# Reordering of the per-round work on the Pool, Scalar, Vector and Tensor engines in the pipelined main loop

A Trainium2 kernel in raw Bass, reviewed for correctness before it was run.

## The reference

~~~python
import numpy as np
import jax
import jax.numpy as jnp
def _softmax(x, axis=-1):
    return jax.nn.softmax(x, axis=axis)
def _gelu(x):
    return jax.nn.gelu(x, approximate=True)
def _silu(x):
    return jax.nn.silu(x)
def _sigmoid(x):
    return jax.nn.sigmoid(x)
def _layernorm(x, axis=-1, eps=1e-05):
    m = jnp.mean(x, axis=axis, keepdims=True)
    v = jnp.var(x, axis=axis, keepdims=True)
    return (x - m) / jnp.sqrt(v + eps)
def _scatter_add(tgt, idx, src, axis=0):
    return tgt.at[idx].add(src)
def _segment_sum(src, seg, n):
    return jax.ops.segment_sum(src, seg, n)
kernel_name = 'mk_adj_ffn_d2_adj_r2_054f98'
def setup_inputs(seed: int=0):
    np.random.seed(seed)
    _w = jnp.asarray
    def _rec_inputs():
        import jax
        import jax.numpy as jnp
        _gk = jax.random.key(seed)
        x = 7.22e-05 + 1 * jax.random.normal(jax.random.fold_in(_gk, 1), (64, 128, 128), jnp.float32)
        _a = jax.random.bernoulli(jax.random.fold_in(_gk, 2), 0.125, (64, 128, 128))
        _a = jnp.logical_or(_a, jnp.swapaxes(_a, -1, -2))
        _a = jnp.logical_or(_a, jnp.eye(128, dtype=bool))
        adj = _a.astype(jnp.int32)
        return (x, adj)
    x, adj = _rec_inputs()
    def _L0_gnn_setup():
        import jax, jax.numpy as jnp
        import numpy as np
        NEG_INF = -1000000000.0
        LEAKY_ALPHA = 0.2
        key = jax.random.key(seed)
        k1, k2, k3, k4 = jax.random.split(key, 4)
        B, N, Din, Dout = (16, 1024, 128, 128)
        h = jax.random.normal(k1, (B, N, Din), dtype=jnp.float32)
        adj = jax.random.randint(k2, (B, N, N), 0, 2, dtype=jnp.int32)
        W = jax.random.normal(k3, (Din, Dout), dtype=jnp.float32) * (1.0 / np.sqrt(Din))
        a = jax.random.normal(k4, (2 * Dout,), dtype=jnp.float32) * (1.0 / np.sqrt(2 * Dout))
        return {'h': h, 'adj': adj, 'W': W, 'a': a}
    _L0_gnn_all = _L0_gnn_setup()
    _L0_gnn_in = {k: v for k, v in _L0_gnn_all.items() if k in ('W', 'a')}
    del _L0_gnn_all
    def _L0_ffn_setup():
        import jax, jax.numpy as jnp
        import numpy as np
        E, D, H, TOP_K = (6, 128, 128, 2)
        ROUTER_H = D // 2
        key = jax.random.key(seed)
        ks = jax.random.split(key, 12)
        s = 1.0 / np.sqrt(D)
        sh = 1.0 / np.sqrt(H)
        sr = 1.0 / np.sqrt(ROUTER_H)
        return {'features': jax.random.normal(ks[0], (8, 2048, D), dtype=jnp.float32), 'router_w1': jax.random.uniform(ks[1], (D, ROUTER_H), jnp.float32, -s, s), 'router_b1': jnp.zeros((ROUTER_H,), jnp.float32), 'router_w2': jax.random.uniform(ks[2], (ROUTER_H, E), jnp.float32, -sr, sr), 'router_b2': jnp.zeros((E,), jnp.float32), 'expert_w1': jax.random.uniform(ks[3], (E, D, H), jnp.float32, -s, s), 'expert_b1': jnp.zeros((E, H), jnp.float32), 'expert_w2': jax.random.uniform(ks[4], (E, H, H), jnp.float32, -sh, sh), 'expert_b2': jnp.zeros((E, H), jnp.float32), 'expert_w3': jax.random.uniform(ks[5], (E, H, D), jnp.float32, -sh, sh), 'expert_b3': jnp.zeros((E, D), jnp.float32)}
    _L0_ffn_all = _L0_ffn_setup()
    _L0_ffn_in = {k: v for k, v in _L0_ffn_all.items() if k in ('router_w1', 'router_b1', 'router_w2', 'router_b2', 'expert_w1', 'expert_b1', 'expert_w2', 'expert_b2', 'expert_w3', 'expert_b3')}
    del _L0_ffn_all
    def _L1_gnn_setup():
        import jax, jax.numpy as jnp
        import numpy as np
        NEG_BIG = -9000000000000000.0
        key = jax.random.key(seed)
        k1, k2, k3, k4 = jax.random.split(key, 4)
        B, N, FIN, FOUT = (8, 1024, 128, 128)
        inp = jax.random.normal(k1, (B, N, FIN), dtype=jnp.float32)
        adj = jax.random.randint(k2, (B, N, N), 0, 2, dtype=jnp.int32)
        W = jax.random.normal(k3, (FIN, FOUT), dtype=jnp.float32) * (1.414 / np.sqrt(FIN))
        a = jax.random.normal(k4, (2 * FOUT, 1), dtype=jnp.float32) * 0.1
        return {'input': inp, 'adj': adj, 'W': W, 'a': a}
    _L1_gnn_all = _L1_gnn_setup()
    _L1_gnn_in = {k: v for k, v in _L1_gnn_all.items() if k in ('W', 'a')}
    del _L1_gnn_all
    def _L1_ffn_setup():
        import math
        import jax, jax.numpy as jnp
        import numpy as np
        CAPACITY_FACTOR = 1.25
        TOP_K = 2
        LN_EPS = 1e-05
        def _layer_norm(x, gamma, beta):
            mu = jnp.mean(x, axis=-1, keepdims=True)
            var = jnp.var(x, axis=-1, keepdims=True)
            return (x - mu) * jax.lax.rsqrt(var + LN_EPS) * gamma + beta
        key = jax.random.key(seed)
        ks = jax.random.split(key, 4)
        B, S, D, F, E = (8, 2048, 128, 256, 8)
        x = jax.random.normal(ks[0], (B, S, D), dtype=jnp.float32)
        Wr = jax.random.normal(ks[1], (D, E), dtype=jnp.float32) / np.sqrt(D)
        br = jnp.zeros((E,), jnp.float32)
        W1 = jax.random.normal(ks[2], (E, D, F), dtype=jnp.float32) / np.sqrt(D)
        b1 = jnp.zeros((E, F), jnp.float32)
        W2 = jax.random.normal(ks[3], (E, F, D), dtype=jnp.float32) / np.sqrt(F)
        b2 = jnp.zeros((E, D), jnp.float32)
        gamma = jnp.ones((D,), jnp.float32)
        beta = jnp.zeros((D,), jnp.float32)
        return {'x': x, 'Wr': Wr, 'br': br, 'W1': W1, 'b1': b1, 'W2': W2, 'b2': b2, 'gamma': gamma, 'beta': beta}
    _L1_ffn_all = _L1_ffn_setup()
    _L1_ffn_in = {k: v for k, v in _L1_ffn_all.items() if k in ('Wr', 'br', 'W1', 'b1', 'W2', 'b2', 'gamma', 'beta')}
    del _L1_ffn_all
    return {'x': x, 'adj': adj, 'L0_gnn_W': _L0_gnn_in['W'], 'L0_gnn_a': _L0_gnn_in['a'], 'L0_ffn_router_w1': _L0_ffn_in['router_w1'], 'L0_ffn_router_b1': _L0_ffn_in['router_b1'], 'L0_ffn_router_w2': _L0_ffn_in['router_w2'], 'L0_ffn_router_b2': _L0_ffn_in['router_b2'], 'L0_ffn_expert_w1': _L0_ffn_in['expert_w1'], 'L0_ffn_expert_b1': _L0_ffn_in['expert_b1'], 'L0_ffn_expert_w2': _L0_ffn_in['expert_w2'], 'L0_ffn_expert_b2': _L0_ffn_in['expert_b2'], 'L0_ffn_expert_w3': _L0_ffn_in['expert_w3'], 'L0_ffn_expert_b3': _L0_ffn_in['expert_b3'], 'L1_gnn_W': _L1_gnn_in['W'], 'L1_gnn_a': _L1_gnn_in['a'], 'L1_ffn_Wr': _L1_ffn_in['Wr'], 'L1_ffn_br': _L1_ffn_in['br'], 'L1_ffn_W1': _L1_ffn_in['W1'], 'L1_ffn_b1': _L1_ffn_in['b1'], 'L1_ffn_W2': _L1_ffn_in['W2'], 'L1_ffn_b2': _L1_ffn_in['b2'], 'L1_ffn_gamma': _L1_ffn_in['gamma'], 'L1_ffn_beta': _L1_ffn_in['beta']}
def reference(x, adj, L0_gnn_W, L0_gnn_a, L0_ffn_router_w1, L0_ffn_router_b1, L0_ffn_router_w2, L0_ffn_router_b2, L0_ffn_expert_w1, L0_ffn_expert_b1, L0_ffn_expert_w2, L0_ffn_expert_b2, L0_ffn_expert_w3, L0_ffn_expert_b3, L1_gnn_W, L1_gnn_a, L1_ffn_Wr, L1_ffn_br, L1_ffn_W1, L1_ffn_b1, L1_ffn_W2, L1_ffn_b2, L1_ffn_gamma, L1_ffn_beta):
    import jax
    import jax.numpy as jnp
    def _L0_gnn_ref(h, adj, W, a):
        import jax, jax.numpy as jnp
        import numpy as np
        NEG_INF = -1000000000.0
        LEAKY_ALPHA = 0.2
        Wh = jnp.einsum('bnd,de->bne', h, W)
        Dout = Wh.shape[-1]
        a1, a2 = (a[:Dout], a[Dout:])
        f_i = Wh @ a1
        f_j = Wh @ a2
        e = f_i[:, :, None] + f_j[:, None, :]
        e = jax.nn.leaky_relu(e, negative_slope=LEAKY_ALPHA)
        e = jnp.where(adj > 0, e, NEG_INF)
        alpha = jax.nn.softmax(e, axis=-1)
        out = jnp.einsum('bij,bjd->bid', alpha, Wh)
        return jax.nn.elu(out)
    def _L0_ffn_ref(features, router_w1, router_b1, router_w2, router_b2, expert_w1, expert_b1, expert_w2, expert_b2, expert_w3, expert_b3):
        import jax, jax.numpy as jnp
        import numpy as np
        E, D, H, TOP_K = (6, 128, 128, 2)
        ROUTER_H = D // 2
        rh = jax.nn.relu(features @ router_w1 + router_b1)
        expert_logits = jax.nn.softmax(rh @ router_w2 + router_b2, axis=-1)
        top_w, top_i = jax.lax.top_k(expert_logits, TOP_K)
        routing_weights = jax.nn.softmax(top_w, axis=-1)
        h1 = jax.nn.relu(jnp.einsum('bsd,edh->bseh', features, expert_w1) + expert_b1)
        h2 = jax.nn.relu(jnp.einsum('bseh,ehf->bsef', h1, expert_w2) + expert_b2)
        expert_out = jnp.einsum('bsef,efo->bseo', h2, expert_w3) + expert_b3
        sel = jnp.take_along_axis(expert_out, top_i[:, :, :, None], axis=2)
        combined = jnp.sum(sel * routing_weights[..., None], axis=2)
        return combined
    def _L1_gnn_ref(input, adj, W, a):
        import jax, jax.numpy as jnp
        import numpy as np
        NEG_BIG = -9000000000000000.0
        alpha = 0.2
        h = jnp.matmul(input, W)
        F = h.shape[-1]
        a1, a2 = (a[:F, 0], a[F:, 0])
        s1 = jnp.einsum('bnf,f->bn', h, a1)
        s2 = jnp.einsum('bnf,f->bn', h, a2)
        e = s1[:, :, None] + s2[:, None, :]
        e = jax.nn.leaky_relu(e, negative_slope=alpha)
        e = jnp.where(adj > 0, e, NEG_BIG)
        attention = jax.nn.softmax(e, axis=2)
        h_prime = jnp.matmul(attention, h)
        return jax.nn.elu(h_prime)
    def _L1_ffn_ref(x, Wr, br, W1, b1, W2, b2, gamma, beta):
        import math
        import jax, jax.numpy as jnp
        import numpy as np
        CAPACITY_FACTOR = 1.25
        TOP_K = 2
        LN_EPS = 1e-05
        def _layer_norm(x, gamma, beta):
            mu = jnp.mean(x, axis=-1, keepdims=True)
            var = jnp.var(x, axis=-1, keepdims=True)
            return (x - mu) * jax.lax.rsqrt(var + LN_EPS) * gamma + beta
        B, S, D = x.shape
        E = Wr.shape[1]
        N = B * S
        K = TOP_K
        logits = jnp.mean(x, axis=1) @ Wr + br
        routing_weights = jax.nn.softmax(logits, axis=-1)
        capacity = float(math.ceil(N * CAPACITY_FACTOR / E))
        expected_loads = routing_weights.sum(axis=0) * (N / B)
        scale = jnp.where(expected_loads > capacity, capacity / expected_loads, 1.0)
        routing_weights = jax.nn.softmax(routing_weights * scale, axis=-1)
        rw_tok = jnp.broadcast_to(routing_weights[:, None, :], (B, S, E)).reshape(N, E)
        top_w, top_i = jax.lax.top_k(rw_tok, K)
        top_w = jax.nn.softmax(top_w, axis=-1)
        xf = x.reshape(N, D)
        h = jax.nn.gelu(jnp.einsum('nd,edf->enf', xf, W1) + b1[:, None, :], approximate=False)
        y = jnp.einsum('enf,efd->end', h, W2) + b2[:, None, :]
        w_dense = jnp.zeros((N, E), x.dtype).at[jnp.arange(N)[:, None], top_i].add(top_w)
        out = jnp.einsum('ne,end->nd', w_dense, y).reshape(B, S, D)
        out = _layer_norm(out + x, gamma, beta)
        return out
    x = x + _L0_gnn_ref(_layernorm(x, axis=-1), adj, L0_gnn_W, L0_gnn_a)
    x = x + _L0_ffn_ref(_layernorm(x, axis=-1), L0_ffn_router_w1, L0_ffn_router_b1, L0_ffn_router_w2, L0_ffn_router_b2, L0_ffn_expert_w1, L0_ffn_expert_b1, L0_ffn_expert_w2, L0_ffn_expert_b2, L0_ffn_expert_w3, L0_ffn_expert_b3)
    x = x + _L1_gnn_ref(_layernorm(x, axis=-1), adj, L1_gnn_W, L1_gnn_a)
    x = x + _L1_ffn_ref(_layernorm(x, axis=-1), L1_ffn_Wr, L1_ffn_br, L1_ffn_W1, L1_ffn_b1, L1_ffn_W2, L1_ffn_b2, L1_ffn_gamma, L1_ffn_beta)
    return x
_drawn_inputs = setup_inputs
def setup_inputs(seed=0):
    import zlib
    import numpy as np
    out = dict(_drawn_inputs(seed))
    spreads = {'L0_ffn_router_b1': (0.0, 0.1),
     'L0_ffn_router_b2': (0.0, 0.1),
     'L0_ffn_expert_b1': (0.0, 0.1),
     'L0_ffn_expert_b2': (0.0, 0.1),
     'L0_ffn_expert_b3': (0.0, 0.1),
     'L1_ffn_br': (0.0, 0.1),
     'L1_ffn_b1': (0.0, 0.371),
     'L1_ffn_b2': (0.0, 0.1),
     'L1_ffn_gamma': (1.0, 0.2),
     'L1_ffn_beta': (0.0, 0.1)}
    factors = {}
    for name, (base, spread) in spreads.items():
        noise = np.random.default_rng([zlib.crc32(name.encode()), seed]).standard_normal(out[name].shape)
        drawn = base * np.exp(spread * noise) if base else spread * noise
        out[name] = jnp.asarray(drawn.astype(out[name].dtype))
    for name, factor in factors.items():
        out[name] = (out[name] * factor).astype(out[name].dtype)
    return out
~~~

## The kernel before

This version passed the check below.

Parts that the change does not touch are left out, as marked.

~~~python
import concourse.bass as bass
from concourse import mybir
F32 = mybir.dt.float32
F32R = mybir.dt.float32r
BF16 = mybir.dt.bfloat16
I32 = mybir.dt.int32
U32 = mybir.dt.uint32
ALU = mybir.AluOpType
ACT = mybir.ActivationFunctionType
AX = mybir.AxisListType.X
P = 128
NG = 64
GG = 4
N = NG // GG
GW = GG * P
E0 = 6
RH = 64
E1 = 8
FF = 256
FC = FF // P
SLOPE = 0.2
EPS = 1e-5
MASKED = -5.0e9
LIFT = 2.0 ** 120
JUST_BELOW = -1e-30
CAPACITY = float(-(-NG * P * 5 // (4 * E1)))
SLOTS = 6
ROUTE = 18
KW = 9 * E0
LEAD = {"norm0": 3, "attn0": 2, "route": 1, "experts": 0, "attn1": -1, "pool": -2}
# ... lines 31 to 41 left out
def norm_stage(nc, name):
    st = {}
    st["stats"] = nc.alloc_sbuf_tensor(name + "_stats", [P, GG, 6], F32)
    st["turn"] = nc.alloc_sbuf_tensor(name + "_turn", [P, 1], F32)
    st["mv"] = nc.alloc_sbuf_tensor(name + "_mean_var", [P, GG, 2], F32)
    st["vare"] = nc.alloc_sbuf_tensor(name + "_var_eps", [P, GG], F32)
    st["rstd"] = nc.alloc_sbuf_tensor(name + "_rstd", [P, GG], F32)
    st["stats_ready"] = nc.alloc_semaphore(name + "_stats_ready")
    st["var_ready"] = nc.alloc_semaphore(name + "_var_ready")
    st["vare_ready"] = nc.alloc_semaphore(name + "_vare_ready")
    st["shift"] = nc.alloc_sbuf_tensor(name + "_shift", [P, GG], F32)
    st["shift0"] = nc.alloc_sbuf_tensor(name + "_shift0", [P, GG], F32)
    st["rstd_ready"] = nc.alloc_semaphore(name + "_rstd_ready")
    st["shift_step"] = nc.alloc_semaphore(name + "_shift_step")
    st["xn_ready"] = nc.alloc_semaphore(name + "_xn_ready")
    return st
def norm_measure(st, v, src, g):
# ... lines 59 to 66 left out
    last.then_inc(st["var_ready"], 1)
def norm_root(st, p, eps, minus_half, g):
    p.wait_ge(st["var_ready"], g + 1)
    p.tensor_tensor(st["vare"][:, :], st["mv"][:, :, 1], eps[:, :], ALU.add).then_inc(st["vare_ready"], 1)
    p.wait_ge(st["vare_ready"], g + 1)
    need(p, st["xn_ready"], g)
    p.tensor_tensor(st["rstd"][:, :], st["vare"][:, :], minus_half[:, :], ALU.pow).then_inc(st["rstd_ready"], 1)
def norm_shift(st, p, minus_one, g):
    p.wait_ge(st["rstd_ready"], g + 1)
    p.tensor_tensor(st["shift0"][:, :], st["mv"][:, :, 0], st["rstd"][:, :], ALU.mult).then_inc(st["shift_step"], 1)
    p.wait_ge(st["shift_step"], 2 * g + 1)
    p.tensor_tensor(st["shift"][:, :], st["shift0"][:, :], minus_one[:, :], ALU.mult)\
        .then_inc(st["shift_step"], 1)
def norm_apply_act(st, a, dst, src, g):
    a.wait_ge(st["shift_step"], 2 * g + 2)
    for t in range(GG):
# ... lines 83 to 91 left out
def attn_stage(nc, name, bank):
    st = {}
    def sb(what, cols=GW, dt=F32):
        return nc.alloc_sbuf_tensor(name + "_" + what, [P, cols], dt)
    def sem(what):
        return nc.alloc_semaphore(name + "_" + what)
# ... lines 98 to 136 left out
def attn_pe_transpose_xn(st, pe, ident, g):
    pe.wait_ge(st["norm"]["xn_ready"], g + 1)
    need(pe, st["y_ready"], g)
    for t in range(GG):
        last = pe.transpose(st["bank"][:, t * P:(t + 1) * P], st["xn"][:, t * P:(t + 1) * P], ident[:, :])
    last.then_inc(st["xnT_done"], 1)
def attn_pe_project(st, pe, g):
    pe.wait_ge(st["xnT_ready"], g + 1)
# ... lines 145 to 163 left out
def attn_pe_aggregate(st, pe, g):
# ... lines 165 to 168 left out
    last.then_inc(st["agg_done"], 1)
def attn_act_xnT(st, a, g):
    a.wait_ge(st["xnT_done"], g + 1)
    need(a, st["z_done"], g)
    a.activation(st["xnT"][:, :], st["bank"][:, :], ACT.Copy).then_inc(st["xnT_ready"], 1)
def attn_act_wh(st, a, g):
    a.wait_ge(st["wh_done"], g + 1)
    need(a, st["agg_done"], g)
    a.activation(st["wh"][:, :], st["bank"][:, :], ACT.Copy).then_inc(st["wh_ready"], 1)
def attn_act_z(st, a, g):
    a.wait_ge(st["z_done"], g + 1)
    need(a, st["elu_ready"], g)
    a.activation(st["z"][:, :], st["bank"][:, :], ACT.Copy).then_inc(st["z_ready"], 1)
def attn_act_exp(st, a, g):
    a.wait_ge(st["lk_ready"], g + 1)
    a.wait_ge(st["nm_ready"], g + 1)
# ... lines 185 to 189 left out
    last.then_inc(st["pr_ready"], 1)
def attn_act_prT(st, a, g):
    a.wait_ge(st["prT_done"], g + 1)
    need(a, st["x_ready"], g)
    a.activation(st["prT"][:, :], st["bank"][:, :], ACT.Copy).then_inc(st["prT_ready"], 1)
def attn_act_elu(st, a, g):
    a.wait_ge(st["y_ready"], g + 1)
    a.activation(st["lk"][:, :], st["z"][:, :], ACT.Exp).then_inc(st["yexp_ready"], 1)
    a.wait_ge(st["yexp_ready"], g + 1)
    a.activation(st["pr"][:, :], st["lk"][:, :], ACT.Relu, bias=1.0, scale=-1.0).then_inc(st["yneg_ready"], 1)
def attn_dve_scores(st, v, g):
    v.wait_ge(st["z_ready"], g + 1)
    v.scalar_tensor_tensor(st["lk"][:, :], st["z"][:, :], SLOPE, st["z"][:, :], ALU.mult, ALU.max)\
# ... lines 203 to 219 left out
def attn_pool_residual(st, p, x, g):
    p.wait_ge(st["elu_ready"], g + 1)
    p.tensor_tensor(x[:, cols(g)], x[:, cols(g)], st["prT"][:, :], ALU.add).then_inc(st["x_ready"], 1)
def build(nc, A, out):
    def sb(name, shape, dt=F32):
        return nc.alloc_sbuf_tensor(name, shape, dt)
    def sem(name):
        return nc.alloc_semaphore(name)
    bank = [nc.alloc_psum_tensor("bank%d" % b, [P, GW], F32) for b in range(8)]
# ... lines 229 to 309 left out
    bias2_dram = nc.dram_tensor("bias2_scratch", (NG, P), F32).ap()
# ... lines 311 to 374 left out
    EARLY = 16 * 6
    SMALL = 16 * 16
    LATE = 16 * 10
# ... lines 378 to 392 left out
    with nc.Block() as block:
        @block.sync
        def _(sp):
            xg = A["x"].rearrange("(g t) p d -> g p t d", t=GG)
            ag = A["adj"].rearrange("(g t) p d -> g p t d", t=GG)
            def load(g, par):
                settle(sp, const_ready)
                need(sp, x_loaded, 16 * g)
                sp.dma_start(tiles(x[:, cols(g)]), xg[g] if isinstance(g, int) else
                             xg[bass.ds(g, 1)].rearrange("a p t d -> p (a t) d")).then_inc(x_loaded, 16)
                settle(sp, const_ready)
                need(sp, adj_loaded, 16 * g)
                need(sp, mask_ready, g - 1)
                sp.dma_start(tiles(adj_in[:, par, :]), ag[g] if isinstance(g, int) else
                             ag[bass.ds(g, 1)].rearrange("a p t d -> p (a t) d")).then_inc(adj_loaded, 16)
            load(0, 0)
            sp.dma_start(at0["w"][:, :], A["L0_gnn_W"]).then_inc(early_loaded, 16)
# ... lines 410 to 445 left out
        def _(p):
            p.memset(minus_half[:, :], -0.5).then_inc(const_ready, 1)
            p.memset(eps[:, :], EPS).then_inc(const_ready, 1)
            p.memset(minus_one[:, :], -1.0).then_inc(const_ready, 1)
            p.memset(ones[:, :], 1.0).then_inc(const_ready, 1)
            p.memset(ident[:, :], 0.0).then_inc(const_step, 1)
# ... lines 452 to 477 left out
            p.dma_start(W1[:, :, 0:FF], A["L1_ffn_W1"].rearrange("e d f -> d e f")).then_inc(late_loaded, 16)
            for c in range(FC):
                p.dma_start(W2[:, :, c * P:(c + 1) * P], w2d[:, :, c, :]).then_inc(late_loaded, 16)
            with nc.allow_non_contiguous_dma(reason="bias columns, once"):
                for c in range(FC):
                    p.dma_start(W1[:, :, FF + c], A["L1_ffn_b1"][:, c * P:(c + 1) * P].rearrange("e p -> p e"))\
                        .then_inc(late_loaded, 16)
            p.dma_start(wr[:, :], A["L1_ffn_Wr"]).then_inc(late_loaded, 16)
            p.dma_start(br[:, :], A["L1_ffn_br"].partition_broadcast(NG)).then_inc(late_loaded, 16)
            p.dma_start(B2[:, :], A["L1_ffn_b2"]).then_inc(late_loaded, 16)
            p.dma_start(gamma[:, :], A["L1_ffn_gamma"].partition_broadcast(P)).then_inc(late_loaded, 16)
            p.dma_start(beta[:, :], A["L1_ffn_beta"].partition_broadcast(P)).then_inc(late_loaded, 16)
            def body(i, i0):
                if live("attn1", i0):
                    norm_root(at1["norm"], p, eps, minus_half, i - 1)
                if live("attn0", i0, -1):
                    attn_pool_residual(at0, p, x, i + 1)
                if live("route", i0):
                    norm_root(rn, p, eps, minus_half, i + 1)
                if live("attn1", i0, -1):
                    attn_pool_residual(at1, p, x, i - 2)
                if live("pool", i0):
                    g = i - 2
                    norm_root(pn, p, eps, minus_half, g)
                    norm_shift(pn, p, minus_one, g)
                    p.tensor_copy(rstd3[:, bass.ds(g * GG, GG)], pn["rstd"][:, :])
                    p.wait_ge(pn["shift_step"], 2 * g + 2)
                    p.tensor_copy(shift3[:, bass.ds(g * GG, GG)], pn["shift"][:, :]).then_inc(moments_ready, 1)
                if live("norm0", i0):
                    norm_root(at0["norm"], p, eps, minus_half, i + 3)
                    norm_shift(at0["norm"], p, minus_one, i + 3)
            rounds(p, body)
            p.wait_ge(late_loaded, LATE)
            def group(g, g0, par):
                need(p, fin_ready, g - 1)
                p.tensor_tensor(tiles(xb[par][:, :]), tiles(x[:, cols(g)]),
                                beta[:, :].unsqueeze(1).broadcast_to([P, GG, P]), ALU.add).then_inc(xb_ready, 1)
                if g0 > 0:
                    norm_root(fn, p, eps, minus_half, g - 1)
                    norm_shift(fn, p, minus_one, g - 1)
                p.wait_ge(b2b_loaded, 16 * g + 16)
                p.wait_ge(res_normed, g + 1)
                p.tensor_tensor(res[:, :], res[:, :], b2b[par][:, :], ALU.add).then_inc(res_ready, 1)
                if g0 > 0:
                    finish(g - 1, 1 - par)
            def finish(g, par):
                p.wait_ge(fn["xn_ready"], g + 1)
                p.tensor_tensor(tiles(sm[par][:, :]), tiles(sm[par][:, :]),
                                gamma[:, :].unsqueeze(1).broadcast_to([P, GG, P]), ALU.mult)\
                    .then_inc(scaled_ready, 1)
                p.wait_ge(scaled_ready, g + 1)
                p.wait_ge(xb_ready, g + 1)
# ... lines 530 to 533 left out
            with p.Fori(4, N - 1, 2) as g:
                group(g, 4, 0)
                group(g + 1, 5, 1)
            norm_root(fn, p, eps, minus_half, N - 1)
            norm_shift(fn, p, minus_one, N - 1)
            finish(N - 1, 1)
        @block.scalar
        def _(a):
            with nc.allow_non_contiguous_dma(reason="bias columns, once"):
                a.dma_start(at0["a"][:, :], A["L0_gnn_a"].rearrange("(t p) -> p t", p=P)).then_inc(early_loaded, 16)
                a.dma_start(at1["a"][:, :], A["L1_gnn_a"].rearrange("(t p) a -> p (t a)", p=P))\
                    .then_inc(early_loaded, 16)
                a.dma_start(h1[:, :, :].rearrange("p a f -> p (a f)")[:, 0:E0 * P],
                            A["L0_ffn_expert_w1"].rearrange("e d h -> d e h")).then_inc(early_loaded, 16)
                a.dma_start(h2[:, 0, 0:RH], A["L0_ffn_router_w1"]).then_inc(early_loaded, 16)
                a.dma_start(rb1[:, :], A["L0_ffn_router_b1"].unsqueeze(1)).then_inc(small_loaded, 16)
                a.dma_start(rw2[0:RH, :], A["L0_ffn_router_w2"]).then_inc(small_loaded, 16)
                a.dma_start(rw2[RH:RH + 1, :], A["L0_ffn_router_b2"].unsqueeze(0)).then_inc(small_loaded, 16)
                a.dma_start(b1[:, :], A["L0_ffn_expert_b1"].rearrange("e p -> p e")).then_inc(small_loaded, 16)
                a.dma_start(b2[:, :], A["L0_ffn_expert_b2"].rearrange("e p -> p e")).then_inc(small_loaded, 16)
                for q in range(9):
                    a.dma_start(b3[q * E0:(q + 1) * E0, :], A["L0_ffn_expert_b3"]).then_inc(small_loaded, 16)
                a.dma_start(w2[:, :, :], A["L0_ffn_expert_w2"].rearrange("e d h -> d e h"))\
                    .then_inc(small_loaded, 16)
                a.dma_start(w3[:, :, :], A["L0_ffn_expert_w3"].rearrange("e d h -> d e h"))\
                    .then_inc(small_loaded, 16)
            def relu2(n, e):
                a.wait_ge(l2_done, n + 1)
                need(a, h2w_ready, n - 1)
                a.activation(h2[:, e % 2, :], b_h2[:, :], ACT.Relu, bias=b2[:, e:e + 1]).then_inc(h2_ready, 1)
            def relu1(n, e):
                a.wait_ge(l1_done, n + 1)
                a.activation(h1[:, e % 2, :], b_h1[:, :], ACT.Relu, bias=b1[:, e:e + 1]).then_inc(h1_ready, 1)
            def x_tile(g):
                return lambda t: x[:, bass.ds(g * GW + t * P, P)]
            def buf_tile(buf):
                return lambda t: buf[:, t * P:(t + 1) * P]
            a.wait_ge(small_loaded, SMALL)
            a.wait_ge(split_step, 12)
            def body(i, i0):
                run = live("experts", i0)
                for s in range(SLOTS):
                    n = i * E0 + s
                    if s == 1 and live("attn0", i0):
                        attn_act_wh(at0, a, i + 2)
                    if s == 2 and live("attn1", i0):
                        attn_act_xnT(at1, a, i - 1)
                    if s == 3:
                        if live("attn1", i0):
                            attn_act_wh(at1, a, i - 1)
                    if s == 4 and live("attn0", i0):
                        attn_act_prT(at0, a, i + 2)
                    if run:
                        relu2(n, s)
                    if s == 0:
                        if live("attn1", i0, -1):
                            attn_act_prT(at1, a, i - 2)
                        if live("attn0", i0):
                            attn_act_xnT(at0, a, i + 2)
                    if s == 2 and live("attn0", i0):
                        attn_act_z(at0, a, i + 2)
                    if s == 4 and live("attn1", i0):
                        attn_act_z(at1, a, i - 1)
                    if s == 2 and live("route", i0):
                        g = i + 1
                        a.wait_ge(r_xnT_done, g + 1)
                        need(a, l1_done, (g - 1) * E0)
                        a.activation(xnTh[:, (i0 + 1) % 2, :], b_misc[:, :], ACT.Copy).then_inc(xnTh_ready, 1)
                    if s == 3 and live("route", i0):
                        g = i + 1
                        a.wait_ge(rh_done, g + 1)
                        need(a, lg_done, g)
                        a.activation(rh[0:RH, :], b_misc[0:RH, :], ACT.Relu, bias=rb1[:, :]).then_inc(rh_ready, 1)
                    if run and s < SLOTS - 1:
                        relu1(n + 1, s + 1)
                    if s == SLOTS - 1 and live("experts", i0, 1):
                        relu1(n + 1, 0)
                    if s == 5 and live("pool", i0):
                        g = i - 2
                        a.wait_ge(p_xnT_done, g + 1)
                        for t in range(GG):
                            m = bass.ds(g * GG + t, 1)
                            last = a.activation(xnT3[:, bass.ds(g * GW + t * P, P)], b_misc[:, t * P:(t + 1) * P],
                                                ACT.Copy, accum_out=msum[:, m])
                        last.then_inc(xnT3_ready, 1)
                    if s == 0 and live("attn0", i0, -1):
                        attn_act_elu(at0, a, i + 1)
                    if s == 1 and live("attn1", i0, -1):
                        attn_act_elu(at1, a, i - 2)
                    if s == 3 and live("attn0", i0):
                        attn_act_exp(at0, a, i + 2)
                    if s == 4:
                        if live("pool", i0):
                            need(a, p_xnT_done, i - 2)
                            norm_apply_act(pn, a, buf_tile(p_xn), x_tile(i - 2), i - 2)
                        if live("route", i0):
                            a.wait_ge(route_step, ROUTE * (i + 1) + 2)
                            a.activation(pe0[:, :, :], lgd[:, :, :], ACT.Exp).then_inc(pe0_ready, 1)
                    if s == 5:
                        if live("attn1", i0):
                            attn_act_exp(at1, a, i - 1)
                        if live("norm0", i0):
                            need(a, at0["xnT_done"], i + 3)
                            norm_apply_act(at0["norm"], a, buf_tile(at0["xn"]), x_tile(i + 3), i + 3)
                        if live("route", i0):
                            a.wait_ge(route_step, ROUTE * (i + 1) + 7)
                            a.activation(pq[:, :, :], pd[:, :, :], ACT.Exp).then_inc(pq_ready, 1)
            rounds(a, body)
            for at, dst, src in ((3, hd[:, 3, :], hd[:, 1, :]), (12, hd[:, 8, :], hd[:, 7, :]),
                                 (19, hd[:, 11, 0:2], hd[:, 10, 0:2])):
                a.wait_ge(head_dve, at)
                a.activation(dst, src, ACT.Exp).then_inc(head_act, 1)
            def gelus(m, wpar):
                par = wpar % 2
                a.wait_ge(up_done, m + 1)
                need(a, down_done, m - 1)
                for k in range(2):
                    for c in range(FC):
                        s = slice((FC * k + c) * P, (FC * k + c + 1) * P)
                        last = a.activation(hid[par][:, s], bank[par][:, s], ACT.Gelu,
                                            bias=w1c[wpar][:, k, FF + c:FF + c + 1])
                last.then_inc(gelu_ready, 1)
            def group(g, g0, par):
                for t in range(GG):
                    gelus(GG * g + t, t)
                    if t == 1:
                        need(a, sum_ready, g)
                        for q in range(GG):
                            m = bass.ds(g * GG + q, 1)
                            last = a.activation(res[:, q * P:(q + 1) * P], x_tile(g)(q), ACT.Identity,
                                                bias=shift3[:, m], scale=rstd3[:, m])
                        last.then_inc(res_normed, 1)
                    if t == 2 and g0 > 0:
                        norm_apply_act(fn, a, buf_tile(sm[1 - par]), buf_tile(sm[1 - par]), g - 1)
            for g in range(4):
                group(g, g, g % 2)
            with a.Fori(4, N - 1, 2) as g:
                group(g, 4, 0)
                group(g + 1, 5, 1)
            norm_apply_act(fn, a, buf_tile(sm[1]), buf_tile(sm[1]), N - 1)
        @block.vector
        def _(v):
            v.wait_ge(early_loaded, EARLY)
            raw = h1[:, :, :].rearrange("p a f -> p (a f)")[:, 0:E0 * P]
            v.tensor_copy(w1h[:, :], raw).then_inc(split_step, 1)
            v.tensor_copy(rw1h[:, :], h2[:, 0, 0:RH]).then_inc(split_step, 1)
            v.wait_ge(split_step, 2)
            v.tensor_tensor(w1l[:, :], raw, w1h[:, :].bitcast(F32), ALU.subtract).then_inc(split_step, 1)
# ... lines 682 to 686 left out
            for j, at in enumerate((at0, at1)):
                v.wait_ge(wa_done, 2)
                v.tensor_copy(at["wa"][:, :], b_misc[:, 2 * j:2 * j + 2]).then_inc(wa_ready, 1)
            v.wait_ge(wa_ready, 2)
            v.wait_ge(const_ready, 8)
# ... lines 692 to 709 left out
            v.scalar_tensor_tensor(b3p[:, :], b3a[:, 2, :], rowpart[:, 2:3], b3r[:, 1, :], ALU.mult, ALU.add)\
                .then_inc(split_step, 1)
            v.memset(rh[RH:RH + 1, :], 1.0).then_inc(split_step, 1)
            def x_tile(g):
                return lambda t: x[:, bass.ds(g * GW + t * P, P)]
            def buf_tile(buf):
                return lambda t: buf[:, t * P:(t + 1) * P]
            def make_mask(g, par):
                v.wait_ge(adj_loaded, 16 * g + 16)
                v.tensor_scalar(mask[:, cols(g)], adj_in[:, par, :], 0.0, MASKED, ALU.is_le, ALU.mult)\
                    .then_inc(mask_ready, 1)
            def weigh(n, e):
                v.wait_ge(h2_ready, n + 1)
                v.wait_ge(wb_done, n + 1)
                need(v, l3_done, n - 1)
                v.tensor_tensor(h2w[:, e % 2, :], h2[:, e % 2, :], b_wts[:, :], ALU.mult).then_inc(h2w_ready, 1)
            def route_first(g):
                base = ROUTE * g
                v.wait_ge(lg_done, g + 1)
                v.tensor_copy(lg[:, :, :], b_misc[:, 0:GG * E0].rearrange("p (t e) -> p t e", t=GG))\
                    .then_inc(lg_ready, 1)
# ... lines 731 to 735 left out
            def route_rank(g):
                base = ROUTE * g
                v.wait_ge(pe0_ready, g + 1)
                v.tensor_reduce(psum_[:, :], pe0[:, :, :], AX, ALU.add).then_inc(route_step, 1)
                v.wait_ge(route_step, base + 3)
                v.reciprocal(prc[:, :], psum_[:, :]).then_inc(route_step, 1)
# ... lines 742 to 761 left out
            def route_weights(g):
                base = ROUTE * g
                v.wait_ge(pq_ready, g + 1)
                v.wait_ge(route_step, base + 10)
                v.scalar_tensor_tensor(pqs[:, :, :].rearrange("p t e -> p (t e)"), rank[:, :], 2.0,
# ... lines 767 to 784 left out
                v.tensor_tensor(wparts[:, :, :, 2, :], wr1[:, :, :].unsqueeze(2).broadcast_to([P, GG, 3, E0]),
                                wparts[:, :, :, 1, :], ALU.subtract)\
                    .then_inc(route_step, 1)
            def measure(st, g, source_ready, value):
                settle(v, const_ready)
                if st is pn:
                    need(v, moments_ready, g)
                v.wait_ge(source_ready, value)
                norm_measure(st, v, x_tile(g), g)
            def body(i, i0):
                run = live("experts", i0)
                n = i * E0
                attn0, attn1, route, pool = (live(k, i0) for k in ("attn0", "attn1", "route", "pool"))
                if run:
                    v.wait_ge(wpT_done, i + 1)
                    need(v, wb_done, (i - 1) * E0)
                    v.tensor_copy(wpT[:, i0 % 2, :], b_misc[0:KW, 0:GW // 2].bitcast(BF16)).then_inc(wpT_ready, 1)
                if live("experts", i0, -1):
                    v.wait_ge(l3_done, i * E0)
                    v.tensor_tensor(x[:, cols(i - 1)], b_out[:, :], x[:, cols(i - 1)], ALU.add)\
                        .then_inc(x_experts_ready, 1)
                if attn1:
                    measure(at1["norm"], i - 1, x_experts_ready, i)
                if live("attn0", i0, -1):
                    attn_dve_elu(at0, v, i + 1)
                if live("attn1", i0, -1):
                    attn_dve_y(at1, v, i - 2)
                if run:
                    weigh(n, 0)
                if attn1:
                    need(v, at1["xnT_done"], i - 1)
                    norm_apply(at1["norm"], v, buf_tile(at1["xn"]), x_tile(i - 1), i - 1)
                if route:
                    measure(rn, i + 1, at0["x_ready"], i + 2)
                if live("attn1", i0, -1):
                    attn_dve_elu(at1, v, i - 2)
                if route:
                    need(v, r_xnT_done, i + 1)
                    norm_apply(rn, v, buf_tile(r_xn), x_tile(i + 1), i + 1)
                if run:
                    weigh(n + 1, 1)
                if attn0:
                    attn_dve_scores(at0, v, i + 2)
                if route:
                    g = i + 1
                    par = (i0 + 1) % 2
                    v.wait_ge(xnTh_ready, g + 1)
                    v.tensor_tensor(xnTl[:, par, :], b_misc[:, :], xnTh[:, par, :].bitcast(F32),
                                    ALU.subtract).then_inc(xnTl_ready, 1)
                if run:
                    weigh(n + 2, 2)
                if pool:
                    measure(pn, i - 2, at1["x_ready"], i - 1)
                if run:
                    weigh(n + 3, 3)
                if attn1:
                    attn_dve_scores(at1, v, i - 1)
                if route:
                    route_first(i + 1)
                if live("norm0", i0):
                    measure(at0["norm"], i + 3, x_loaded, 16 * (i + 3) + 16)
                    make_mask(i + 3, (i0 + 1) % 2)
                if attn0:
                    attn_dve_rsum(at0, v, i + 2)
                if run:
                    weigh(n + 4, 4)
                if attn0:
                    attn_dve_y(at0, v, i + 2)
                if route:
                    route_rank(i + 1)
                if route:
                    route_weights(i + 1)
                if attn1:
                    attn_dve_rsum(at1, v, i - 1)
                if run:
                    weigh(n + 5, 5)
            rounds(v, body)
            count = [0]
            def step(ins):
                count[0] += 1
                ins.then_inc(head_dve, 1)
                v.wait_ge(head_dve, count[0])
            def h(j, w=E1):
                return hd[:, j, 0:w]
            def softmax(src, e, j):
                step(v.tensor_reduce(h(j, 1), src, AX, ALU.max))
                step(v.tensor_scalar(e, src, h(j, 1), None, ALU.subtract))
            def softmax_end(e, dst, j, nth):
                v.wait_ge(head_act, nth)
                step(v.tensor_reduce(h(j, 1), e, AX, ALU.add))
                step(v.reciprocal(h(j, 1), h(j, 1)))
                step(v.tensor_scalar(dst, e, h(j, 1), None, ALU.mult))
            v.wait_ge(late_loaded, LATE)
            v.wait_ge(head_pe, 1)
            step(v.scalar_tensor_tensor(h(0), b_misc[0:NG, 0:E1], 1.0 / P, br[:, :], ALU.mult, ALU.add))
            softmax(h(0), h(1), 2)
            softmax_end(h(3), h(4), 2, 1)
            v.wait_ge(head_pe, 2)
            step(v.tensor_scalar(h(5), b_misc[0:NG, 0:E1], float(P), None, ALU.mult))
            step(v.reciprocal(h(5), h(5)))
            step(v.tensor_scalar(h(5), h(5), CAPACITY, 1.0, ALU.mult, ALU.min))
# ... lines 886 to 941 left out
        def _(pe):
# ... lines 943 to 954 left out
            def layer1(n, g, par, e):
# ... lines 956 to 958 left out
                pe.matmul(b_h1[:, :], w1h[:, ws], xnTl[:, par, :], start=False, stop=True)\
                    .then_inc(l1_done, 1)
            def layer2(n, e):
                pe.wait_ge(h1_ready, n + 1)
# ... lines 963 to 985 left out
            def route_transpose(i, i0):
# ... lines 987 to 989 left out
                for t in range(GG):
                    q = slice(t * P, (t + 1) * P)
                    last = pe.transpose(b_misc[:, q], r_xn[:, q], ident[:, :])
                last.then_inc(r_xnT_done, 1)
            def route_hidden(g, par):
                pe.wait_ge(xnTh_ready, g + 1)
                pe.wait_ge(xnTl_ready, g + 1)
                pe.matmul(b_misc[0:RH, :], rw1h[:, :], xnTh[:, par, :], start=True, stop=False)
                pe.matmul(b_misc[0:RH, :], rw1l[:, :], xnTh[:, par, :], start=False, stop=False)
                pe.matmul(b_misc[0:RH, :], rw1h[:, :], xnTl[:, par, :], start=False, stop=True)\
                    .then_inc(rh_done, 1)
            def route_logits(g):
                pe.wait_ge(rh_ready, g + 1)
                for t in range(GG):
                    last = pe.matmul(b_misc[:, t * E0:(t + 1) * E0], rh[:, t * P:(t + 1) * P], rw2[:, :],
                                     start=True, stop=True)
                last.then_inc(lg_done, 1)
            def pool_transpose(i, i0):
                g = i - 2
                pe.wait_ge(pn["xn_ready"], g + 1)
                need(pe, lg_ready, newest(i, i0, "route"))
                need(pe, wpT_ready, newest(i, i0, "experts"))
                need(pe, xnT3_ready, g)
                for t in range(GG):
                    q = slice(t * P, (t + 1) * P)
                    last = pe.transpose(b_misc[:, q], p_xn[:, q], ident[:, :])
                last.then_inc(p_xnT_done, 1)
            def body(i, i0):
                run = live("experts", i0)
# ... lines 1019 to 1027 left out
                if run:
                    pe.wait_ge(route_step, ROUTE * (i + 1))
                    need(pe, xnT3_ready, newest(i - 1, i0 - 1, "pool"))
                if live("experts", i0, -1):
# ... lines 1032 to 1039 left out
                if run:
# ... lines 1041 to 1044 left out
                    layer1(n + 2, i, par, 2)
                if attn0:
                    pe.wait_ge(mask_ready, i + 3)
                    attn_pe_scores(at0, pe, identb, mask, i + 2)
                if run:
                    layer3(n, 0)
                    spread_weights(n + 1, par, 1)
                if attn1:
                    attn_pe_transpose_xn(at1, pe, ident, i - 1)
                if run:
                    layer2(n + 2, 2)
                    layer1(n + 3, i, par, 3)
                if attn1:
                    attn_pe_project(at1, pe, i - 1)
                if route:
                    route_transpose(i, i0)
                if run:
                    layer3(n + 1, 1)
                    spread_weights(n + 2, par, 2)
                if run:
                    layer2(n + 3, 3)
                    layer1(n + 4, i, par, 4)
                if attn1:
                    attn_pe_scores(at1, pe, identb, mask, i - 1)
                if route:
                    route_hidden(i + 1, 1 - par)
                if run:
                    layer3(n + 2, 2)
                    spread_weights(n + 3, par, 3)
                if attn0:
                    attn_pe_transpose_probs(at0, pe, ident, i + 2)
                if run:
                    layer2(n + 4, 4)
                if route:
                    route_logits(i + 1)
                if run:
                    layer1(n + 5, i, par, 5)
                if attn0:
                    attn_pe_aggregate(at0, pe, i + 2)
                if run:
                    layer3(n + 3, 3)
                    spread_weights(n + 4, par, 4)
                if run:
                    layer2(n + 5, 5)
                if live("experts", i0, 1):
                    pe.wait_ge(xnTl_ready, i + 2)
                    layer1(n + 6, i + 1, 1 - par, 0)
                if pool:
                    pool_transpose(i, i0)
                if run:
                    layer3(n + 4, 4)
                    spread_weights(n + 5, par, 5)
            rounds(pe, body)
            pe.wait_ge(late_loaded, LATE)
            pe.wait_ge(xnT3_ready, N)
            pe.matmul(b_misc[0:NG, 0:E1], msum[:, :], wr[:, :], start=True, stop=True).then_inc(head_pe, 1)
            pe.wait_ge(head_dve, 6)
            pe.matmul(b_misc[0:NG, 0:E1], ones[0:NG, 0:NG], hd[:, 4, :], start=True, stop=True)\
                .then_inc(head_pe, 1)
            pe.wait_ge(head_dve, 29)
            pe.matmul(bank[0][:, 0:4 * NG], ones[0:NG, :], diag[:, :, :].rearrange("p a b -> p (a b)"),
                      start=True, stop=True).then_inc(head_pe, 1)
            pe.transpose(b_misc[0:E1, 0:NG], hd[:, 2, :], ident[0:NG, 0:NG]).then_inc(head_pe, 1)
            pe.wait_ge(head_dve, 30)
            pe.matmul(b_misc[0:NG, 0:P], wdT[:, :], B2[:, :], start=True, stop=True).then_inc(head_pe, 1)
            pe.wait_ge(gw_ready, 1)
            def up(m, wpar):
# ... lines 1112 to 1114 left out
                for k in range(2):
                    for c in range(FC):
                        j = FC * k + c
                        last = pe.matmul(bank[par][:, j * P:(j + 1) * P], w1c[wpar][:, k, c * P:(c + 1) * P],
                                         xnT3[:, bass.ds(m * P, P)], start=True, stop=True)
                last.then_inc(up_done, 1)
            def down(m, gpar, t):
# ... lines 1122 to 1143 left out
_INS = ["x", "adj", "L0_gnn_W", "L0_gnn_a", "L0_ffn_router_w1", "L0_ffn_router_b1", "L0_ffn_router_w2",
# ... lines 1145 to 1147 left out
def kernel(**inputs):
# ... lines 1149 to 1153 left out
    for name in _INS:
        a = _np.ascontiguousarray(inputs[name])
        arrays["in_" + name] = a
        args[name] = nc.dram_tensor("in_" + name, a.shape, mybir.dt.from_np(a.dtype), kind="ExternalInput").ap()
    out = nc.dram_tensor("out_0", (NG, P, P), F32, kind="ExternalOutput").ap()
# ... lines 1159 to 1162 left out
~~~

## The change

The main loop runs six stages of the network on different groups in the same round, and each engine works through its share in program order. The change lists the Scalar engine's work explicitly instead of by expert slot. It moves the items on all four engines to where their inputs should become ready, so that an engine spends less time blocked at the head of its queue. The arithmetic, the buffers, the semaphores and the values waited for are meant to stay the same.

~~~diff
--- before.py
+++ after.py
@@ -495,18 +495,18 @@
                 if live("route", i0):
                     norm_root(rn, p, eps, minus_half, i + 1)
                 if live("attn1", i0, -1):
                     attn_pool_residual(at1, p, x, i - 2)
+                if live("norm0", i0):
+                    norm_root(at0["norm"], p, eps, minus_half, i + 3)
+                    norm_shift(at0["norm"], p, minus_one, i + 3)
                 if live("pool", i0):
                     g = i - 2
                     norm_root(pn, p, eps, minus_half, g)
                     norm_shift(pn, p, minus_one, g)
                     p.tensor_copy(rstd3[:, bass.ds(g * GG, GG)], pn["rstd"][:, :])
                     p.wait_ge(pn["shift_step"], 2 * g + 2)
                     p.tensor_copy(shift3[:, bass.ds(g * GG, GG)], pn["shift"][:, :]).then_inc(moments_ready, 1)
-                if live("norm0", i0):
-                    norm_root(at0["norm"], p, eps, minus_half, i + 3)
-                    norm_shift(at0["norm"], p, minus_one, i + 3)
             rounds(p, body)
             p.wait_ge(late_loaded, LATE)
             def group(g, g0, par):
                 need(p, fin_ready, g - 1)
@@ -571,74 +571,87 @@
             a.wait_ge(small_loaded, SMALL)
             a.wait_ge(split_step, 12)
             def body(i, i0):
                 run = live("experts", i0)
-                for s in range(SLOTS):
-                    n = i * E0 + s
-                    if s == 1 and live("attn0", i0):
-                        attn_act_wh(at0, a, i + 2)
-                    if s == 2 and live("attn1", i0):
-                        attn_act_xnT(at1, a, i - 1)
-                    if s == 3:
-                        if live("attn1", i0):
-                            attn_act_wh(at1, a, i - 1)
-                    if s == 4 and live("attn0", i0):
-                        attn_act_prT(at0, a, i + 2)
-                    if run:
-                        relu2(n, s)
-                    if s == 0:
-                        if live("attn1", i0, -1):
-                            attn_act_prT(at1, a, i - 2)
-                        if live("attn0", i0):
-                            attn_act_xnT(at0, a, i + 2)
-                    if s == 2 and live("attn0", i0):
-                        attn_act_z(at0, a, i + 2)
-                    if s == 4 and live("attn1", i0):
-                        attn_act_z(at1, a, i - 1)
-                    if s == 2 and live("route", i0):
-                        g = i + 1
-                        a.wait_ge(r_xnT_done, g + 1)
-                        need(a, l1_done, (g - 1) * E0)
-                        a.activation(xnTh[:, (i0 + 1) % 2, :], b_misc[:, :], ACT.Copy).then_inc(xnTh_ready, 1)
-                    if s == 3 and live("route", i0):
-                        g = i + 1
-                        a.wait_ge(rh_done, g + 1)
-                        need(a, lg_done, g)
-                        a.activation(rh[0:RH, :], b_misc[0:RH, :], ACT.Relu, bias=rb1[:, :]).then_inc(rh_ready, 1)
-                    if run and s < SLOTS - 1:
-                        relu1(n + 1, s + 1)
-                    if s == SLOTS - 1 and live("experts", i0, 1):
-                        relu1(n + 1, 0)
-                    if s == 5 and live("pool", i0):
-                        g = i - 2
-                        a.wait_ge(p_xnT_done, g + 1)
-                        for t in range(GG):
-                            m = bass.ds(g * GG + t, 1)
-                            last = a.activation(xnT3[:, bass.ds(g * GW + t * P, P)], b_misc[:, t * P:(t + 1) * P],
-                                                ACT.Copy, accum_out=msum[:, m])
-                        last.then_inc(xnT3_ready, 1)
-                    if s == 0 and live("attn0", i0, -1):
-                        attn_act_elu(at0, a, i + 1)
-                    if s == 1 and live("attn1", i0, -1):
-                        attn_act_elu(at1, a, i - 2)
-                    if s == 3 and live("attn0", i0):
-                        attn_act_exp(at0, a, i + 2)
-                    if s == 4:
-                        if live("pool", i0):
-                            need(a, p_xnT_done, i - 2)
-                            norm_apply_act(pn, a, buf_tile(p_xn), x_tile(i - 2), i - 2)
-                        if live("route", i0):
-                            a.wait_ge(route_step, ROUTE * (i + 1) + 2)
-                            a.activation(pe0[:, :, :], lgd[:, :, :], ACT.Exp).then_inc(pe0_ready, 1)
-                    if s == 5:
-                        if live("attn1", i0):
-                            attn_act_exp(at1, a, i - 1)
-                        if live("norm0", i0):
-                            need(a, at0["xnT_done"], i + 3)
-                            norm_apply_act(at0["norm"], a, buf_tile(at0["xn"]), x_tile(i + 3), i + 3)
-                        if live("route", i0):
-                            a.wait_ge(route_step, ROUTE * (i + 1) + 7)
-                            a.activation(pq[:, :, :], pd[:, :, :], ACT.Exp).then_inc(pq_ready, 1)
+                attn0, attn1, route, pool = (live(k, i0) for k in ("attn0", "attn1", "route", "pool"))
+                n = i * E0
+                if run:
+                    relu2(n, 0)
+                if live("attn1", i0, -1):
+                    attn_act_prT(at1, a, i - 2)
+                if attn0:
+                    attn_act_xnT(at0, a, i + 2)
+                if run:
+                    relu1(n + 1, 1)
+                if live("attn0", i0, -1):
+                    attn_act_elu(at0, a, i + 1)
+                if attn0:
+                    attn_act_wh(at0, a, i + 2)
+                if run:
+                    relu2(n + 1, 1)
+                    relu1(n + 2, 2)
+                if live("attn1", i0, -1):
+                    attn_act_elu(at1, a, i - 2)
+                if run:
+                    relu2(n + 2, 2)
+                if attn0:
+                    attn_act_z(at0, a, i + 2)
+                if attn1:
+                    attn_act_xnT(at1, a, i - 1)
+                if run:
+                    relu1(n + 3, 3)
+                if attn0:
+                    attn_act_exp(at0, a, i + 2)
+                if attn1:
+                    attn_act_wh(at1, a, i - 1)
+                if run:
+                    relu2(n + 3, 3)
+                if route:
+                    g = i + 1
+                    a.wait_ge(r_xnT_done, g + 1)
+                    need(a, l1_done, (g - 1) * E0)
+                    a.activation(xnTh[:, (i0 + 1) % 2, :], b_misc[:, :], ACT.Copy).then_inc(xnTh_ready, 1)
+                if run:
+                    relu1(n + 4, 4)
+                if live("norm0", i0):
+                    need(a, at0["xnT_done"], i + 3)
+                    norm_apply_act(at0["norm"], a, buf_tile(at0["xn"]), x_tile(i + 3), i + 3)
+                if attn0:
+                    attn_act_prT(at0, a, i + 2)
+                if run:
+                    relu2(n + 4, 4)
+                if route:
+                    g = i + 1
+                    a.wait_ge(rh_done, g + 1)
+                    need(a, lg_done, g)
+                    a.activation(rh[0:RH, :], b_misc[0:RH, :], ACT.Relu, bias=rb1[:, :]).then_inc(rh_ready, 1)
+                if attn1:
+                    attn_act_z(at1, a, i - 1)
+                if run:
+                    relu1(n + 5, 5)
+                if pool:
+                    need(a, p_xnT_done, i - 2)
+                    norm_apply_act(pn, a, buf_tile(p_xn), x_tile(i - 2), i - 2)
+                if route:
+                    a.wait_ge(route_step, ROUTE * (i + 1) + 2)
+                    a.activation(pe0[:, :, :], lgd[:, :, :], ACT.Exp).then_inc(pe0_ready, 1)
+                if run:
+                    relu2(n + 5, 5)
+                if live("experts", i0, 1):
+                    relu1(n + 6, 0)
+                if attn1:
+                    attn_act_exp(at1, a, i - 1)
+                if route:
+                    a.wait_ge(route_step, ROUTE * (i + 1) + 7)
+                    a.activation(pq[:, :, :], pd[:, :, :], ACT.Exp).then_inc(pq_ready, 1)
+                if pool:
+                    g = i - 2
+                    a.wait_ge(p_xnT_done, g + 1)
+                    for t in range(GG):
+                        m = bass.ds(g * GG + t, 1)
+                        last = a.activation(xnT3[:, bass.ds(g * GW + t * P, P)], b_misc[:, t * P:(t + 1) * P],
+                                            ACT.Copy, accum_out=msum[:, m])
+                    last.then_inc(xnT3_ready, 1)
             rounds(a, body)
             for at, dst, src in ((3, hd[:, 3, :], hd[:, 1, :]), (12, hd[:, 8, :], hd[:, 7, :]),
                                  (19, hd[:, 11, 0:2], hd[:, 10, 0:2])):
                 a.wait_ge(head_dve, at)
@@ -824,36 +837,35 @@
                 if run:
                     weigh(n + 1, 1)
                 if attn0:
                     attn_dve_scores(at0, v, i + 2)
+                if run:
+                    weigh(n + 2, 2)
                 if route:
                     g = i + 1
                     par = (i0 + 1) % 2
                     v.wait_ge(xnTh_ready, g + 1)
                     v.tensor_tensor(xnTl[:, par, :], b_misc[:, :], xnTh[:, par, :].bitcast(F32),
                                     ALU.subtract).then_inc(xnTl_ready, 1)
-                if run:
-                    weigh(n + 2, 2)
-                if pool:
-                    measure(pn, i - 2, at1["x_ready"], i - 1)
-                if run:
-                    weigh(n + 3, 3)
-                if attn1:
-                    attn_dve_scores(at1, v, i - 1)
-                if route:
-                    route_first(i + 1)
                 if live("norm0", i0):
                     measure(at0["norm"], i + 3, x_loaded, 16 * (i + 3) + 16)
                     make_mask(i + 3, (i0 + 1) % 2)
+                if pool:
+                    measure(pn, i - 2, at1["x_ready"], i - 1)
                 if attn0:
                     attn_dve_rsum(at0, v, i + 2)
                 if run:
+                    weigh(n + 3, 3)
+                if route:
+                    route_first(i + 1)
+                if attn1:
+                    attn_dve_scores(at1, v, i - 1)
+                if attn0:
+                    attn_dve_y(at0, v, i + 2)
+                if run:
                     weigh(n + 4, 4)
-                if attn0:
-                    attn_dve_y(at0, v, i + 2)
                 if route:
                     route_rank(i + 1)
-                if route:
                     route_weights(i + 1)
                 if attn1:
                     attn_dve_rsum(at1, v, i - 1)
                 if run:
@@ -1074,14 +1086,13 @@
                 if attn0:
                     attn_pe_transpose_probs(at0, pe, ident, i + 2)
                 if run:
                     layer2(n + 4, 4)
+                    layer1(n + 5, i, par, 5)
+                if attn0:
+                    attn_pe_aggregate(at0, pe, i + 2)
                 if route:
                     route_logits(i + 1)
-                if run:
-                    layer1(n + 5, i, par, 5)
-                if attn0:
-                    attn_pe_aggregate(at0, pe, i + 2)
                 if run:
                     layer3(n + 3, 3)
                     spread_weights(n + 4, par, 4)
                 if run:
~~~

## The check

The check is the build for the chip, then a run in the instruction-level simulator with its race detector on. The run must end, and the outputs must be finite and agree with the reference within bounds. The ways it can end:

A. it passes
B. a data race: two accesses to the same memory (SBUF, PSUM or DRAM) that nothing orders, a PSUM bank conflict among them
C. a semaphore race: a wait that different increments can meet, or an increment or clear that is not ordered with a wait and can change what the wait sees
D. deadlock or hang: instructions wait on each other for ever, whether the build finds the cycle, the simulator stops, or the run times out
E. NaN or inf turns up in an output or on the way
F. wrong values: finite, but they differ from the reference by more than the check allows
G. a read of memory that was never written or still holds another tile's data, or an access out of bounds
H. the build refuses the kernel: no space, an operand or instruction that the hardware rules do not allow, or a check of the builder such as low-precision accumulation
I. the chip stops the program with an error

## The review, before the run

Only program order changes. Two things can break: a cycle of waits, or an ordering that used to come free from program order.

**Deadlock, steady round i, n = 6i.** The first nine Scalar items, the first twelve Vector items and the first four Pool items keep their order, so the elided start of the Tensor body meets the same partners. The rest, in order:

- `relu2(n + 2, 2)` now precedes `attn_act_xnT(at1, …)`. `layer2(n + 2, 2)` comes before `attn_pe_project(at1, …)` on the Tensor engine, so it needs no xnT.
- `weigh(n + 2, 2)` now precedes xnTl. It needs `spread_weights(n + 2)`, which sits behind the at1 projection, `route_transpose` and `layer3(n + 1)`. Those need at1 xnT, the rn normalisation and `weigh(n + 1)`, all earlier. It does not need xnTh.
- xnTh now follows exp(at0), wh(at1) and `relu2(n + 3, 3)`. exp needs the at0 scores, before xnTl on Vector. `layer2(n + 3)` precedes `route_hidden`. xnTl then gets its input.
- The norm0 apply waits for `shift_step`. That comes from Pool, after the at1 residual, and from the norm0 measure, which directly follows xnTl. Pool and Vector both now do norm0 before pool, so they agree.
- prT(at0) needs `attn_pe_transpose_probs`, behind `route_hidden` (xnTh, xnTl) and `layer3(n + 2)` (`weigh(n + 2)`). All are earlier.
- rh moved behind `relu2(n + 4, 4)`. `layer2(n + 4)`, `layer1(n + 5)` and the aggregate all precede `route_logits`, so none waits for rh.
- `route_first` needs `route_logits`, hence prT(at0) and rh. Vector has by then issued `weigh(n + 3)`, whose `spread_weights(n + 3)` precedes the probability transpose.
- pe0, exp(at1), pq: exp(at1) needs `attn_dve_scores(at1)`, issued before `route_rank`. pq needs `route_rank` only, and `route_weights` follows pq.
- xnT3 is last. `pool_transpose` needs the pn apply and `lg_ready`, both earlier. Its successor is the next round's wait on `xnT3_ready`.

The filling and draining rounds drop whole stages from the same orders, which adds no edge.

**Implicit orderings.**

- `relu1` has no `need` of its own for h1. It relies on `relu2(n)` preceding `relu1(n + 1)`; the new list keeps strict alternation through `relu1(n + 6, 0)`.
- xnTh/xnTl parity: `need(a, l1_done, (g - 1) * E0)` covers all six layers of group g-2.
- at0 xn is written earlier, but `need(a, at0["xnT_done"], i + 3)` covers the transposes of group i+2.
- norm0's mv, read by Pool in `norm_shift`: the at0 scores still precede the next measure, and their `z_ready` descends from the earlier `xn_ready`. For pn, `need(v, moments_ready, g)` covers it.
- `rstd` and `shift` are protected from the apply by `need(p, st["xn_ready"], g)`; Pool's own copies of pn's `rstd` and `shift` are covered by `need(v, moments_ready, g)`, which Pool learns of through `var_ready`. The two norms interchanged on Pool share no tiles that either writes.
- z, lk, pr and prT are ordered by `elu_ready`, `y_ready` and `x_ready`; none of these waits moved away from its operation.

**PSUM.** The Trainium skill's PSUM page says any two engines on one bank and quadrant collide, reads included. b_misc keeps its sequence: wpT, route transpose, hidden, logits, pool transpose. Each hand-over has a wait: xnTl on `xnTh_ready`, hidden on both, logits on `rh_ready`, pool on `lg_ready`. Moving logits behind `layer1(n + 5)` and the at0 aggregate changes timing only, not this sequence.

**Counts and indices.** Every item appears once per round as before. `relu1(n + 6, 0)` equals the old `relu1(n + 1, 0)` at slot 5. `route_step` is still 18 per group, with waits at +2 and +7. `n`, `g` and the stage flags are defined before use.

**Numerics, shapes, dtypes.** Operands are unchanged.

The least trusted place is the Scalar stretch from exp(at0) to rh. It interlocks with Vector's xnTl and norm0 measure and with Tensor's `route_hidden`, and parts of the Tensor body and of `norm_measure` are elided. Every edge found there points backwards in a common order.

Chances: A 0.89, B 0.04, C 0.01, D 0.04, E 0.003, F 0.01, G 0.003, H 0.003, I 0.001.

Forecast: A.

## The result

The version passed the check.

## Which parts matter

Each of these was run through the same check:

- the change without its part at lines 499 to 499 (from `if live("pool", i0):`) of the kernel before: deadlocked ("DeadlockException: Deadlock detected! / simulate(): machine quiescent with 44 timeline(s) still parked — deadlock: /   core 0 I-110: parked on SemWait { wait: SyncWait { sync_type: semaphore, id: 180, ant_name: Some("mask_ready"), wait_mode: sem_ge_reg, wait_value: None, wait_reg: Some("SP_SP___fori_64_i_snap_67") }, receive_overhead_ns: 0 }")
- the change without its part at lines 506 to 640 (from `if live("norm0", i0):`) of the kernel before: failed with a data race ("RaceCondition: Single-core race (core 0) / READ(at0_var_eps) without proper synchronization with prior op WRITE(at0_var_eps) which is Pool instruction #38, but this READ is only synchronized with Pool instructions through #36. / Prior Instruction I-254 :  PL TensorTensor wait:S[at0_var_ready]>=1 out=[dt.float32@at0_var_eps_set:[[4, 128], [1, 4]]] in=[dt.float32@at0_mean_var_set+1:[[8, 128], [2, 4]], dt.float32@eps_set:[[4, 128], [1, 4]]] op=AluOpType.add  update:S[at0_vare_ready]++1")
- the change without its part at lines 828 to 828 (from `if route:`) of the kernel before: deadlocked ("DeadlockException: Deadlock detected! / simulate(): machine quiescent with 27 timeline(s) still parked — deadlock: /   core 0 I-2404: parked on SemWait { wait: SyncWait { sync_type: semaphore, id: 198, ant_name: Some("wb_done"), wait_mode: sem_ge_imm, wait_value: Some(4), wait_reg: None }, receive_overhead_ns: 11 }")

## Why

The change moves whole work items and leaves operands, semaphores and waited values as they were. So three properties decide: each item still runs exactly once per round, the new orders contain no cycle of waits, and no reuse of a buffer loses an ordering that program order gave it. The full change ran to the end with values within the check's bounds and no race report. The runs with a part left out speak mainly to the first property.

**Once per round.** Each of these runs splits a move in half.

- Without the insertion at line 499, `norm_root(at0["norm"], …)` and its `norm_shift` are gone from Pool, because the old copy is still deleted. The Scalar `norm_apply_act` waits for `shift_step` increments that no instruction makes. The printed timeline, parked on `mask_ready`, belongs to SP's `load`, which is downstream of that.
- Without the part at lines 506 to 640, the old Pool copy stays beside the new one, with the old Scalar order. The second copy writes `vare` again. Its `p.wait_ge(st["vare_ready"], g + 1)` is already met by the first copy's increment, so its pow reads `vare` with nothing ordering it after that second write. The message shows `at0_var_ready]>=1`, so this is group 0. It also fits that four instructions of the first copy precede #38 and that the wait `shift_step >= 1` covers only #36.
- Without the insertion at line 828, `weigh(n + 2, 2)` is missing. On Tensor, `layer3(n + 2, 2)` stands before `spread_weights(n + 3, par, 3)`. On Vector, `weigh(n + 3, 3)` comes next among the weighings. The value 4 in `wb_done` is `n + 1` for n = 3, the fourth expert of round 0. Vector waits for `spread_weights`, and Tensor stands before it at `layer3`. That `layer3` waits for `h2w_ready` is inferred, since its body is left out.

**No cycle.** The tightest place is the Scalar norm0 apply, now before prT(at0) and `rh`.

- Scalar waits there for `shift_step`, which Pool gives after Vector's norm0 measure.
- That measure now stands directly after xnTl and before `route_first`. xnTl needs xnTh, which Scalar issues before the apply.
- Had the measure stayed behind `route_first` while the apply moved, the engines would have closed a ring. Scalar at the apply stands before `rh`. Tensor at `route_logits` waits for `rh_ready`. Vector at `route_first` waits for `lg_done` and stands before the measure. That is a deadlock by the printed waits; not run.

The second tight place is `weigh(n + 2, 2)` before xnTl. It holds because `spread_weights(n + 2, par, 2)` precedes `route_hidden` on Tensor. Moving `weigh(n + 3, 3)` there as well would hang: its `spread_weights` follows `route_hidden`, which waits for `xnTl_ready`. Not run.

**Reuse.** `rstd` and `shift` stay guarded from the apply by `need(p, st["xn_ready"], g)`, and pn's also from Pool's own copies by `need(v, moments_ready, g)`; at0's xn is guarded by `need(a, at0["xnT_done"], i + 3)`, and xnTh by `need(a, l1_done, (g - 1) * E0)`. These waits travelled with their operations. b_misc keeps its sequence of users.

**Not settled.** No run keeps every item and undoes one reordering alone, so none shows which position is necessary. The run without lines 506 to 640 stopped on the duplicated Pool work, so it says nothing of the old Scalar order against the new Vector order. Any saving in time is not shown.

## On a chip

The pass says nothing of time, so whether the new order saves any on a chip rests on nothing shown. b_misc still passes between Tensor, Scalar and Vector, and the Trainium skill's PSUM page says an overlap of two engines in one bank and quadrant raises an error and mostly gives wrong data to a colliding read; here hand-over semaphores, some of them perhaps in lines left out, and each engine's program order keep them apart, and the race detector reported nothing.

## The review in hindsight

The forecast was right. The deciding step was walking the new Scalar list item by item against Vector and Tensor, above all the line that norm0's inputs come from "the norm0 measure, which directly follows xnTl". That is the placement that lets the apply stand before `rh`. The review did not spell out the ring that the old Vector placement would have closed; that would have shown why the moves on the two engines belong together.

One statement is stricter than the code. The review says `relu1` relies on `relu2(n)` preceding `relu1(n + 1)`. With two halves, `h1[:, e % 2, :]`, the half that `relu1(n + 1)` writes was last read by `layer2(n - 1)` (inferred, since most of its body is left out), so `relu2(n - 1)` going first frees it, and so does `relu1`'s own wait on `l1_done`, since `layer2(n - 1)` precedes `layer1(n + 1)` on Tensor. The conclusion stands.

The claim "Every item appears once per round as before" got one sentence, yet the runs with a part left out show it is what a half-applied move breaks at once.

## What to carry to other kernels

When work moves within an engine's program, first check that every moved item is deleted once and inserted once: a lost copy hung this kernel, and a doubled copy met its own counted wait early and raced. Then, for each item moved earlier, follow its wait through the other engines' program orders and check that every producer on the way stands before anything that needs the items it overtook. Reuse guards must still stand before the operation they guard, on its engine, and a reuse that no wait guards, only program order, must be traced again in the new order.
